# A change to a kernel

A Trainium2 kernel in Tile for eight cores. Each change is traced through the code before it is run; then its result is given, and at the end why.

## The inputs

From the reference program:

~~~python
kernel_name = 'mk_flamingo_gated_d1_seqx_r8_34ac9a'
~~~

The reference program's inputs, by name, type and shape, before any split over the cores:

~~~text
x: bfloat16 [16, 128, 256]
ctx_2048: bfloat16 [16, 128, 256]
g_xattn: bfloat16 [1]
g_ffn: bfloat16 [1]
L0_xattn_ssm_kernel: bfloat16 [16, 256]
L0_xattn_D: bfloat16 [16]
L0_ffn_w_norm: bfloat16 [256]
L0_ffn_w_router: bfloat16 [256, 32]
L0_ffn_w_gate: bfloat16 [32, 256, 176]
L0_ffn_w_up: bfloat16 [32, 256, 176]
L0_ffn_w_down: bfloat16 [32, 176, 256]
L0_ffn_sw_gate: bfloat16 [256, 704]
L0_ffn_sw_up: bfloat16 [256, 704]
L0_ffn_sw_down: bfloat16 [704, 256]
L0_ffn_w_shared_gate: bfloat16 [256, 1]
~~~

## The kernel

This version passes the check below.

~~~python
from concourse import mybir, bass
from concourse.masks import make_identity
BF = mybir.dt.bfloat16
F32 = mybir.dt.float32
F16 = mybir.dt.float16
U16 = mybir.dt.uint16
U8 = mybir.dt.uint8
I32 = mybir.dt.int32
ALU = mybir.AluOpType
ACT = mybir.ActivationFunctionType
ALL = ("core_a", "core_b", "hbm")
FT = [(0, 128), (128, 128), (256, 128), (384, 128), (512, 128), (640, 64)]
def bc(a, dim, n):
    shp = list(a.shape)
    shp[dim] = n
    return a.broadcast_to(shp)
def input_shard_spec():
    return {
        "x": (None, ALL, None),
        "ctx_2048": (None, ALL, None),
        "L0_xattn_ssm_kernel": (ALL, None),
        "L0_xattn_D": (ALL,),
        "L0_ffn_w_gate": (ALL, None, None),
        "L0_ffn_w_up": (ALL, None, None),
        "L0_ffn_w_down": (ALL, None, None),
    }
def kernel(tc, ins, outs):
    nc = tc.nc
    out = outs[0]
    G = [list(range(8))]
    pid = nc.partition_id()
    def kernel(sb, cp, psum_mm, psum_tr, psum_acc, every, mall, yall, fin):
        v, s, g, te, sy = nc.vector, nc.scalar, nc.gpsimd, nc.tensor, nc.sync
        def T(shape, dt=BF, name=None, pool=sb):
            return pool.tile(shape, dt, name=name)
        def mm(name="mm"):
            return psum_mm.tile([128, 512], F32, name=name, tag="mm")
        def tr(shape, dt, name="tr"):
            return psum_tr.tile(shape, dt, name=name, tag="tr")
        def acc(name="acc"):
            return psum_acc.tile([128, 512], F32, name=name, tag="acc")
        rows = lambda a, t: a[:, :, :].rearrange("b r l -> (b r) l")[t * 128:(t + 1) * 128, :]
        rows2 = lambda a: a[:, :, :].rearrange("b r l -> (b r) l").rearrange("(t p) l -> p t l", t=2)
        kp = nc.dram_tensor("kp", [2, 384], BF)
        ka = kp.ap()
        ctx_sb = T([128, 2, 256], name="ctx_sb")
        x_sb = T([128, 2, 256], name="x_sb")
        wz = T([128, 512], name="wz")
        Dsb = T([128, 2], name="Dsb")
        gg = T([128, 2], name="gg")
        Tk = T([128, 2, 256], name="Tk")
        wr = T([128, 2, 33], name="wr")
        wn = T([128, 2], name="wn")
        swg = T([128, 2, 704], name="swg")
        swu = T([128, 2, 704], name="swu")
        swd = T([128, 6, 256], name="swd")
        wg = T([128, 4, 2, 176], name="wg")
        wu = T([128, 4, 2, 176], name="wu")
        wd = T([88, 4, 2, 256], name="wd")
        dum = T([128, 2], F32, name="dum")
        sy.dma_start(out=ctx_sb[:], in_=rows2(ins["ctx_2048"]))
        s.dma_start(out=ka[:, 128:384], in_=ins["L0_xattn_ssm_kernel"][:, :])
        zer = T([2, 128], name="zer")
        v.memset(zer[:], 0.0)
        sy.dma_start(out=x_sb[:], in_=rows2(ins["x"]))
        sy.dma_start(out=ka[:, 0:128], in_=zer[:])
        sy.dma_start(out=Dsb[:], in_=bc(ins["L0_xattn_D"][:].unsqueeze(0), 0, 128))
        sy.dma_start(out=gg[:, 0:1], in_=bc(ins["g_xattn"][:].unsqueeze(0), 0, 128))
        sy.dma_start(out=gg[:, 1:2], in_=bc(ins["g_ffn"][:].unsqueeze(0), 0, 128))
        sy.dma_start(out=Tk[:], in_=bass.AP(tensor=ka.tensor, offset=ka.offset + 1, ap=[[1, 128], [384, 2], [1, 256]]))
        sy.dma_start(out=wr[:, :, 0:32], in_=ins["L0_ffn_w_router"][:, :].rearrange("(k p) e -> p k e", k=2))
        sy.dma_start(out=wr[:, :, 32:33], in_=ins["L0_ffn_w_shared_gate"][:, :].rearrange("(k p) e -> p k e", k=2))
        sy.dma_start(out=wn[:], in_=ins["L0_ffn_w_norm"][:].rearrange("(k p) -> p k", k=2))
        sy.dma_start(out=swg[:], in_=ins["L0_ffn_sw_gate"][:, :].rearrange("(k p) f -> p k f", k=2))
        sy.dma_start(out=swu[:], in_=ins["L0_ffn_sw_up"][:, :].rearrange("(k p) f -> p k f", k=2))
        sd = ins["L0_ffn_sw_down"]
        sy.dma_start(out=swd[:, 0:5, :], in_=sd[0:640, :].rearrange("(k p) d -> p k d", k=5))
        sy.dma_start(out=swd[0:64, 5, :], in_=sd[640:704, :])
        sy.dma_start(out=wg[:], in_=ins["L0_ffn_w_gate"][:, :, :].rearrange("e (k p) f -> p e k f", k=2))
        sy.dma_start(out=wu[:], in_=ins["L0_ffn_w_up"][:, :, :].rearrange("e (k p) f -> p e k f", k=2))
        sy.dma_start(out=wd[:], in_=ins["L0_ffn_w_down"][:, :, :].rearrange("e (k p) d -> p e k d", k=2))
        v.memset(dum[:], 0.0)
        v.memset(wz[:], 0.0)
        s.activation(dum[:], dum[:], ACT.Tanh)
        ident = T([128, 128], name="ident")
        make_identity(nc, ident[:])
        id32 = T([128, 128], F32, name="id32")
        id16 = T([128, 128], F16, name="id16")
        mhalf = T([128, 2], F32, name="mhalf")
        ones = T([128, 128], name="ones")
        TR = T([128, 128], name="TR")
        Z = T([128, 240], name="Z")
        anti = T([128, 128], name="anti")
        av32 = T([128, 128], F32, name="av32")
        sel = lambda o, i, pat, base, cm: g.affine_select(out=o, in_=i, pattern=pat, compare_op=ALU.is_ge, fill=0.0, base=base, channel_multiplier=cm)
        v.memset(ones[:], 1.0)
        v.memset(av32[:], 1.0 / 256)
        v.memset(anti[:], 0.0)
        v.memset(mhalf[:], -0.5)
        v.tensor_copy(id32[:], ident[:])
        v.tensor_copy(id16[:], ident[:])
        g.affine_select(out=anti[:], in_=anti[:], compare_op=ALU.not_equal, fill=1.0, base=-127, pattern=[[1, 128]], channel_multiplier=1)
        iota16 = T([128, 128, 14], name="iota16")
        g.iota(iota16[:], pattern=[[1, 128], [0, 14]], base=1, channel_multiplier=0, allow_small_or_imprecise_dtypes=True)
        iop = T([128, 1], F32, name="iop")
        g.iota(iop[:], pattern=[[0, 1]], base=1, channel_multiplier=1, allow_small_or_imprecise_dtypes=True)
        rst = T([128, 4, 16], name="rst")
        v.memset(rst[:], 1.0)
        v.memset(rst[:, :, 0:1], 0.0)
        v.memset(Z[:, 0:112], 0.0)
        v.memset(Z[:, 128:240], 1.0)
        def warm(n):
            w = mm("wps")
            for i in range(n):
                te.matmul(w[:], wz[:, 0:128], wz[:], start=True, stop=True)
        warm(4)
        tg = T([128, 2], F32, name="tg")
        crev = T([128, 2, 256], name="crev")
        ca = T([128, 2, 256], name="ca")
        cb = T([128, 2, 256], name="cb")
        kab = [[T([128, 2, 16, 16], name=f"k{w}_{t}") for t in range(2)] for w in range(3)]
        kT2, ka2, kb2 = kab
        for t in range(2):
            c0 = ctx_sb[:, t, 127:128]
            rv = bass.AP(tensor=c0.tensor, offset=c0.offset, ap=[list(c0.ap[0]), [128, 2], [-1, 128]])
            v.tensor_copy(crev[:, t].rearrange("p (a c) -> p a c", a=2), rv)
        v.tensor_scalar(ca[:].bitcast(U16), crev[:].bitcast(U16), 0xFFE0, None, ALU.bitwise_and)
        v.tensor_tensor(cb[:], crev[:], ca[:], ALU.subtract)
        for n, (t, w) in enumerate(((0, 0), (0, 1), (0, 2), (1, 0), (1, 2), (1, 1))):
            pool_, tag_ = ((psum_tr, "tr"), (psum_tr, "tr"), (psum_acc, "acc"), (psum_acc, "acc"), (psum_mm, "mm"), (psum_mm, "mm"))[n]
            pk = pool_.tile([128, 256], BF, name="kT", tag=tag_)
            for lb in range(2):
                te.transpose(pk[:, lb * 128:(lb + 1) * 128], (crev, ca, cb)[w][:, t, lb * 128:(lb + 1) * 128], ident[:])
            src = bc(pk[:].rearrange("p (b j) -> p b j", j=8).unsqueeze(2), 2, 2)
            s.activation(kab[w][t][:].rearrange("p l b (u j) -> p (l b) u j", u=2), src, ACT.Copy, scale=0.25)
            if n == 2:
                s.activation(tg[:], gg[:], ACT.Tanh)
        warm(7)
        st = T([128, 2, 6], F32, name="st")
        mv = T([128, 2, 2], F32, name="mv")
        rt = T([128, 2], F32, name="rt")
        AD = T([128, 2, 128], F16, name="AD")
        for t in range(2):
            v.bn_stats(st[:, t, :], x_sb[:, t, :])
        for t in range(2):
            v.bn_aggr(mv[:, t, :], st[:, t, :])
        v.tensor_scalar(rt[:], mv[:, :, 1], 1e-5, None, ALU.add)
        g.tensor_scalar(AD[:, 0, :], anti[:], Dsb[:, 0:1], None, ALU.mult)
        g.tensor_tensor(rt[:], rt[:], mhalf[:], ALU.pow)
        g.tensor_scalar(AD[:, 1, :], anti[:], Dsb[:, 1:2], None, ALU.mult)
        kv = [[[T([128, 16, 8, 8], F16, name=f"kv{t}{lb}{w}") for w in range(2)] for lb in range(2)] for t in range(2)]
        def mkkv(eng, t, lb, w):
            in0 = bc(kT2[t][:, lb, :, 0:8].unsqueeze(2), 2, 8)
            b0 = (ka2, kb2)[w][t][:, lb, :, 0:8]
            in1 = bass.AP(tensor=b0.tensor, offset=b0.offset, ap=[list(b0.ap[0]), [16, 16], [1, 8], [1, 8]])
            eng.tensor_tensor(kv[t][lb][w][:], in0, in1, ALU.mult)
        TA = T([128, 2, 128], F16, name="TA")
        q = [T([128, 256], F32, name=f"q{t}") for t in range(2)]
        qT2 = [T([128, 2, 16, 16], F32, name=f"qT2_{t}") for t in range(2)]
        pq = [None, None]
        def mkqn(t):
            s.activation(q[t][:], x_sb[:, t, :], ACT.Identity, scale=rt[:, t:t + 1], bias=qb[:, t:t + 1])
        def mkq(t):
            pq[t] = tr([128, 256], F32, "qT")
            for lb in range(2):
                te.transpose(pq[t][:, lb * 128:(lb + 1) * 128], q[t][:, lb * 128:(lb + 1) * 128], id32[:])
            src = bc(pq[t][:].rearrange("p (b j) -> p b j", j=8).unsqueeze(2), 2, 2)
            s.copy(qT2[t][:].rearrange("p l b (u j) -> p (l b) u j", u=2), src)
        qb = T([128, 2], F32, name="qb")
        wnf = T([128, 2], F32, name="wnf")
        mkkv(v, 0, 0, 0)
        mkkv(v, 0, 0, 1)
        v.tensor_scalar(rt[:], rt[:], tg[:, 0:1], 16.0, ALU.mult, ALU.mult)
        v.scalar_tensor_tensor(qb[:], mv[:, :, 0], -1.0, rt[:], ALU.mult, ALU.mult)
        v.tensor_tensor(TA[:], Tk[:, :, 0:128], AD[:], ALU.add)
        mkqn(0)
        mkkv(g, 1, 0, 1)
        mkkv(g, 1, 1, 1)
        mkkv(v, 0, 1, 0)
        mkkv(v, 0, 1, 1)
        mkkv(v, 1, 0, 0)
        v.tensor_scalar(wnf[:], wn[:], (1 + 1e-6) ** -0.5, None, ALU.mult)
        x1T = [acc(f"x1T{t}") for t in range(2)]
        prod = [[T([128, 8, 128], F32, name=f"prod{t}{lo}") for lo in range(2)] for t in range(2)]
        pad = [[T([128, 4, 128], F32, name=f"pad{t}{lo}") for lo in range(2)] for t in range(2)]
        Cs = {}
        def cmm(t, lo, h):
            Cs[t, lo, h] = C = mm("C")
            kvh = lambda lb, w: kv[t][lb][w][:].rearrange("p (b h) d j -> p b h (d j)", h=2)[:, :, h, :]
            Cv = C[:].rearrange("p (b c) -> p b c", b=8)
            terms = [(TA[:, h, :], lo, w) for w in range(2)]
            if lo == 1:
                terms = [(Tk[:, h, 128:256], 0, w) for w in range(2)] + terms
            for i, (st_, lb, w) in enumerate(terms):
                te.matmul(Cv, st_, kvh(lb, w), start=(i == 0), stop=(i == len(terms) - 1))
        def cprod(t, lo, h):
            C = Cs[t, lo, h]
            b0 = qT2[t][:, lo, h, 0:8]
            qv = bass.AP(tensor=b0.tensor, offset=b0.offset, ap=[list(b0.ap[0]), [32, 8], [1, 8], [1, 8]])
            pv = prod[t][lo][:].rearrange("p d (b h j) -> p b h d j", b=8, h=2)[:, :, h]
            v.tensor_tensor(pv, C[:].rearrange("p (b d j) -> p b d j", b=8, d=8), qv, ALU.mult)
        def conv(t, lo, h):
            cmm(t, lo, h)
            cprod(t, lo, h)
        def fold(eng, t, lo, h):
            hv = lambda a: a.rearrange("p d (b h j) -> p d b h j", b=8, h=2)[:, :, :, h]
            eng.tensor_tensor(hv(pad[t][lo][:]), hv(prod[t][lo][:, 0:4]), hv(prod[t][lo][:, 4:8]), ALU.add)
        def fold2(eng, t, lo):
            eng.tensor_tensor(pad[t][lo][:, 0:2], pad[t][lo][:, 0:2], pad[t][lo][:, 2:4], ALU.add)
        def dsum(t, lo):
            if (t, lo) in ((0, 0), (1, 1)):
                for k in range(2):
                    te.matmul(x1T[t][:, k * 128:(k + 1) * 128], x_sb[:, t, k * 128:(k + 1) * 128], ident[:], start=(k == 0), stop=False)
            nd = 4 if (t, lo) == (0, 1) else 2
            for d in range(nd):
                te.matmul(x1T[t][:, lo * 128:(lo + 1) * 128], id32[:], pad[t][lo][:, d, :], start=False, stop=(d == nd - 1 and lo != t))
        wr32 = T([128, 2, 33], F32, name="wr32")
        wrc = T([128, 2, 33], F32, name="wrc")
        cmm(0, 0, 0)
        mkq(0)
        mkqn(1)
        cmm(0, 0, 1)
        cprod(0, 0, 0)
        fold(g, 0, 0, 0)
        cprod(0, 0, 1)
        fold(g, 0, 0, 1)
        fold2(g, 0, 0)
        for k in range(2):
            s.activation(wr32[:, k, :], wr[:, k, :], ACT.Copy, scale=wnf[:, k:k + 1])
        mkkv(v, 1, 1, 0)
        cmm(0, 1, 0)
        cmm(0, 1, 1)
        mkq(1)
        cprod(0, 1, 0)
        fold(g, 0, 1, 0)
        cprod(0, 1, 1)
        fold(g, 0, 1, 1)
        conv(1, 0, 0)
        fold(g, 1, 0, 0)
        conv(1, 0, 1)
        fold(g, 1, 0, 1)
        fold2(g, 1, 0)
        conv(1, 1, 0)
        conv(1, 1, 1)
        fold(v, 1, 1, 0)
        fold(v, 1, 1, 1)
        fold2(v, 1, 1)
        dsum(0, 0)
        dsum(0, 1)
        wm = tr([128, 512], F32, "wm")
        for k in range(2):
            te.matmul(wm[:, 0:33], av32[:], wr32[:, k, :], start=(k == 0), stop=(k == 1))
        v.tensor_tensor(wrc[:], wr32[:], bc(wm[:, 0:33].unsqueeze(1), 1, 2), ALU.subtract)
        sel(TR[:], ones[:], [[1, 128]], 0, -1)
        v.tensor_copy(Z[:, 112:128], TR[:, bass.ds(pid * 16, 16)])
        x1s = [T([128, 256], F32, name=f"x1s{t}") for t in range(2)]
        xT = [T([128, 256], F32, name=f"xT{t}") for t in range(2)]
        lg = [None, None]
        st2 = T([128, 2, 6], F32, name="st2")
        mv2 = T([128, 2, 2], F32, name="mv2")
        rr = [T([128, 1], F32, name=f"rr{t}") for t in range(2)]
        xh = [T([128, 256], F16, name=f"xh{t}") for t in range(2)]
        m8 = [T([128, 8], F32, name=f"m8_{t}") for t in range(2)]
        nm = [T([128, 1], F32, name=f"nm{t}") for t in range(2)]
        mask = [T([128, 32], name=f"mask{t}") for t in range(2)]
        rp = T([128, 2, 32], F32, name="rp")
        lgs = [T([128, 1], F32, name=f"lgs{t}") for t in range(2)]
        x1 = [None, None]
        def xback(t):
            x1[t] = mm("x1")
            for k in range(2):
                te.transpose(x1[t][:, k * 128:(k + 1) * 128], xT[t][:, k * 128:(k + 1) * 128], id32[:])
        def logits(t):
            lg[t] = tr([128, 512], F32, "lg")
            for k in range(2):
                te.matmul(lg[t][:, 0:33], xT[t][:, k * 128:(k + 1) * 128], wrc[:, k, :], start=(k == 0), stop=(k == 1))
        def stats(t):
            v.bn_stats(st2[:, t, :], x1[t][:, 0:256])
            v.bn_aggr(mv2[:, t, :], st2[:, t, :])
            v.tensor_scalar(rr[t][:], mv2[:, t, 1:2], 1e-11 / (1 + 1e-6), None, ALU.add)
            g.tensor_tensor(rr[t][:], rr[t][:], mhalf[:, 0:1], ALU.pow)
        def bcast(dst, src, sem):
            inc = cp.remote_dma_broadcast_einops(dst[:], src[:], remote_sem=cp.sems[sem], repeat="R (b r) l -> S (R r) b l", sizes={"b": 8, "r": 16})
            cp.wait_inc(cp.sems[sem], inc, acquire=[dst[:]])
        def topk(t):
            l32 = lg[t][:, 0:32]
            v.max(m8[t][:], l32)
            v.memset(m8[t][:, 4:8], 3.0e38)
            v.match_replace(rp[:, t, :], m8[t][:], l32, 3.2e38)
            v.tensor_scalar(mask[t][:], rp[:, t, :], 3.1e38, None, ALU.is_ge)
        nb = T([128, 1], F32, name="nb")
        def norm(t):
            if t == 0:
                v.tensor_scalar(xh[t][:], x1[t][:, 0:256], mv2[:, t, 0:1], rr[t][:, 0:1], ALU.subtract, ALU.mult)
                return
            s.activation(xh[t][:], x1[t][:, 0:256], ACT.Identity, scale=rr[t][:, 0:1], bias=nb[:, 0:1])
        def negmax(t):
            v.tensor_scalar(nm[t][:], m8[t][:, 0:1], rr[t][:, 0:1], -1.0, ALU.mult, ALU.mult)
        ex = T([128, 2, 32], F32, name="ex")
        es = T([128, 2], F32, name="es")
        gs = T([128, 2], F32, name="gs")
        px = [None, None]
        xnT = [T([128, 2, 128], F16, name=f"xnT{t}") for t in range(2)]
        def expo(t):
            s.activation(ex[:, t, :], lg[t][:, 0:32], ACT.Exp, scale=rr[t][:, 0:1], bias=nm[t][:, 0:1], accum_out=es[:, t:t + 1])
            s.copy(lgs[t][:], lg[t][:, 32:33])
        def xntr(t):
            px[t] = psum_mm.tile([128, 2, 128], F16, name="xnTp", tag="mm")
            for k in range(2):
                te.transpose(px[t][:, k, :], xh[t][:, k * 128:(k + 1) * 128], id16[:])
        hs = [[T([128, 2, 128], name=f"hs{t}{fp}") for fp in range(3)] for t in range(2)]
        gu = {}
        def up(t, fp):
            gu[t, fp] = G_ = mm("gu")
            for i in range(2):
                f0, fs = FT[fp * 2 + i]
                for w, wt_ in enumerate((swg, swu)):
                    o = (w * 2 + i) * 128
                    for k in range(2):
                        te.matmul(G_[0:fs, o:o + 128], wt_[:, k, f0:f0 + fs], xnT[t][:, k, :], start=(k == 0), stop=(k == 1))
        def act(t, fp):
            G_ = gu[t, fp]
            sg = sb.tile([128, 256], BF, name="sg", tag="sg", bufs=3)
            hv = hs[t][fp][:].rearrange("p i c -> p (i c)")
            for r0, r1, c1 in ([(0, 128, 256)] if fp < 2 else [(0, 64, 256), (64, 128, 128)]):
                s.activation(sg[r0:r1, 0:c1], G_[r0:r1, 0:c1], ACT.Silu)
            for r0, r1, c1 in ([(0, 128, 256)] if fp < 2 else [(0, 64, 256), (64, 128, 128)]):
                v.tensor_tensor(hv[r0:r1, 0:c1], G_[r0:r1, 256:256 + c1], sg[r0:r1, 0:c1], ALU.mult)
        s.copy(xT[0][:], x1T[0][:, 0:256])
        dsum(1, 1)
        dsum(1, 0)
        s.copy(xT[1][:], x1T[1][:, 0:256])
        logits(0)
        xback(0)
        logits(1)
        xback(1)
        v.max(m8[0][:], lg[0][:, 0:32])
        v.memset(m8[0][:, 4:8], 3.0e38)
        v.bn_stats(st2[:, 0, :], x1[0][:, 0:256])
        v.match_replace(rp[:, 0, :], m8[0][:], lg[0][:, 0:32], 3.2e38)
        v.bn_aggr(mv2[:, 0, :], st2[:, 0, :])
        v.tensor_scalar(mask[0][:], rp[:, 0, :], 3.1e38, None, ALU.is_ge)
        v.tensor_scalar(rr[0][:], mv2[:, 0, 1:2], 1e-11 / (1 + 1e-6), None, ALU.add)
        g.tensor_tensor(rr[0][:], rr[0][:], mhalf[:, 0:1], ALU.pow)
        bcast(mall[0], mask[0], 0)
        topk(1)
        bcast(mall[1], mask[1], 1)
        s.copy(x1s[0][:], x1[0][:, 0:256])
        warm(5)
        norm(0)
        bcast(every[0], xh[0], 2)
        stats(1)
        g.tensor_scalar(nb[:], mv2[:, 1, 0:1], rr[1][:, 0:1], -1.0, ALU.mult, ALU.mult)
        negmax(0)
        expo(0)
        norm(1)
        bcast(every[1], xh[1], 3)
        s.copy(x1s[1][:], x1[1][:, 0:256])
        M2 = T([128, 4, 16], name="M2")
        I2 = T([128, 4, 16], name="I2")
        for t in range(2):
            v.tensor_copy(M2[:, :, t * 8:(t + 1) * 8], mall[t][:, :, bass.ds(pid * 4, 4)].rearrange("p b e -> p e b"))
        fl = lambda a: a[:].rearrange("p a b -> p (a b)")
        v.tensor_tensor_scan(fl(I2), fl(rst), fl(M2), 0.0, ALU.mult, ALU.add)
        negmax(1)
        expo(1)
        pw = T([128, 2, 4, 8, 2], name="pw")
        po = acc("po")
        for t in range(2):
            for b in range(8):
                te.matmul(po[:, t * 32:t * 32 + 32], Z[:, 112 - 16 * b:240 - 16 * b], mall[t][:, b, :], start=(t == 0 and b == 0), stop=False)
        for b in range(8):
            te.matmul(po[:, 32:64], ones[:], mall[0][:, b, :], start=False, stop=(b == 7))
        pp = acc("pp")
        pos = pp[:, 0:64].rearrange("p (e b) -> p e b", b=16)
        te.matmul(pos, TR[:], M2[:], start=True, stop=False)
        te.matmul(pos[:, :, 1:16], ones[:], I2[:, :, 0:15], start=False, stop=True)
        posx = T([128, 16, 4], name="posx")
        v.scalar_tensor_tensor(posx[:].rearrange("p b e -> p e b"), pos, 200.0, M2[:], ALU.min, ALU.mult)
        xntr(0)
        for k in range(2):
            s.activation(xnT[0][:, k, :], px[0][:, k, :], ACT.Copy, scale=wnf[:, k:k + 1])
        up(0, 0)
        xntr(1)
        for k in range(2):
            s.activation(xnT[1][:, k, :], px[1][:, k, :], ACT.Copy, scale=wnf[:, k:k + 1])
        Pt = {}
        xe_ps = [None, None]
        xeT = [[T([128, 2, 128], F16, name=f"xeT{ep}{k}") for k in range(2)] for ep in range(2)]
        def mkP(ep, b0, b1):
            Pt[ep, b0] = P = T([128, 128, b1 - b0, 2], name=f"P{ep}_{b0}")
            in0 = bc(posx[:, b0:b1, ep * 2:ep * 2 + 2].unsqueeze(1), 1, 128)
            v.tensor_tensor(P[:], in0, iota16[:].rearrange("p s (a e) -> p s a e", e=2)[:, :, 0:b1 - b0, :], ALU.is_equal)
            for b in range(b0, b1):
                Pt[ep, b] = P[:, :, b - b0, :]
        def gather(ep, b0, b1):
            if b0 == 0:
                xe_ps[ep] = mm(f"xe{ep}")
            for b in range(b0, b1):
                for k in range(2):
                    te.matmul(xe_ps[ep][:, k * 256:(k + 1) * 256].rearrange("p (s e) -> p s e", e=2), every[b // 8][:, b % 8, k * 128:(k + 1) * 128], Pt[ep, b], start=(b == 0 and k == 0), stop=(b == 12 and k == 1))
        def rest():
            with tc.If(need < 128):
                for ep in range(2):
                    mkP(ep, 13, 16)
                for ep in range(2):
                    gather(ep, 13, 16)
        def xevac(ep):
            s.activation(xeT[ep][0][:], xe_ps[ep][:, 0:256].rearrange("p (s e) -> p e s", e=2), ACT.Copy, scale=wnf[:, 0:1])
            v.tensor_scalar(xeT[ep][1][:], xe_ps[ep][:, 256:512].rearrange("p (s e) -> p e s", e=2), wnf[:, 1:2], None, ALU.mult)
        re_ = lambda a: a.rearrange("p (R e) -> p R e", e=4)
        for t in range(2):
            v.scalar_tensor_tensor(pw[:, 0, :, :, t].rearrange("p e R -> p R e"), re_(po[:, t * 32:t * 32 + 32]), 200.0, re_(mask[t][:]), ALU.min, ALU.mult)
        mkP(0, 0, 4)
        v.reciprocal(es[:], es[:])
        for t in range(2):
            v.tensor_scalar(pw[:, 1, :, :, t].rearrange("p e R -> p R e"), ex[:, t, :].rearrange("p (R e) -> p R e", e=4), es[:, t:t + 1], tg[:, 1:2], ALU.mult, ALU.mult)
        cnt = T([128, 1], I32, name="cnt")
        v.tensor_reduce(cnt[96:128, :], pos[96:128, :, 12], axis=mybir.AxisListType.X, op=ALU.min)
        up(0, 1)
        pT_ps = tr([128, 128], BF, "pT")
        te.transpose(pT_ps[:], pw[:].rearrange("p i e R t -> p (i e R t)"), ident[:])
        pT8 = T([64, 128], U8, name="pT8")
        wT = T([128, 128], name="wT")
        s.copy(pT8[:], pT_ps[0:64, :])
        s.copy(wT[64:128, :], pT_ps[64:128, :])
        pd = nc.dram_tensor("pd", [64, 128], U8)
        wdr = nc.dram_tensor("wdr", [64, 128], BF)
        pda, wda = pd.ap(), wdr.ap()
        sy.dma_start(out=pda[:, :], in_=pT8[:])
        s.dma_start(out=wda[:, :], in_=wT[64:128, :])
        s.activation(dum[:], dum[:], ACT.Silu)
        pB, wB = [None] * 4, [None] * 4
        def rowload(dst, a, e):
            w = dst is wB
            dst[e] = sb.tile([128, 8, 2, 128], BF if w else U8, name="wB" if w else "pB", tag="wB" if w else "pB", bufs=3)
            sy.dma_start(out=dst[e][:].rearrange("p R t k -> p (R t k)"), in_=bass.AP(tensor=a.tensor, offset=a.offset + e * 2048, ap=[[0, 128], [1, 2048]]))
        for dst, a, e in ((pB, pda, 0), (pB, pda, 3), (wB, wda, 0), (wB, wda, 3), (pB, pda, 1), (wB, wda, 1)):
            rowload(dst, a, e)
        mkP(0, 4, 9)
        mkP(0, 9, 13)
        mkP(1, 0, 1)
        gather(0, 0, 12)
        gather(1, 0, 1)
        need = nc.values_load(cnt[127:128, 0:1], engines=[mybir.EngineType.PE, mybir.EngineType.DVE])
        rest()
        act(0, 0)
        gather(0, 12, 13)
        xevac(0)
        mkP(1, 1, 7)
        act(0, 1)
        up(0, 2)
        mkP(1, 7, 13)
        r1 = T([128, 2], F32, name="r1")
        b1 = T([128, 2], F32, name="b1")
        b2 = T([128, 2], F32, name="b2")
        gl = T([128, 2], F32, name="gl")
        base = [T([128, 256], F32, name=f"base{t}") for t in range(2)]
        g.tensor_scalar(r1[:], mv2[:, :, 1], 1e-5, None, ALU.add)
        g.tensor_tensor(r1[:], r1[:], mhalf[:], ALU.pow)
        g.tensor_scalar(b1[:], r1[:], tg[:, 1:2], None, ALU.mult)
        g.tensor_tensor(b2[:], b1[:], mv2[:, :, 0], ALU.mult)
        g.tensor_scalar(b2[:], b2[:], -1.0, None, ALU.mult)
        g.tensor_scalar(b1[:], b1[:], 1.0, None, ALU.add)
        for t in range(2):
            g.tensor_scalar(gl[:, t:t + 1], lgs[t][:], rr[t][:, 0:1], None, ALU.mult)
        s.activation(gs[:], gl[:], ACT.Tanh, scale=0.5)
        g.tensor_scalar(gs[:], gs[:], 0.5, 0.5, ALU.mult, ALU.add)
        g.tensor_scalar(gs[:], gs[:], tg[:, 1:2], None, ALU.mult)
        y = [T([128, 256], name=f"y{e}") for e in range(4)]
        incy = [None] * 4
        gue = [None] * 4
        he = [None] * 4
        shp = [acc(f"shp{t}") for t in range(2)]
        def sdown(t):
            for fi, (f0, fs) in enumerate(FT):
                te.matmul(shp[t][:, 0:256], hs[t][fi // 2][0:fs, fi % 2, :], swd[0:fs, fi, :], start=(fi == 0), stop=(fi == 5))
        def addbase(t):
            v.scalar_tensor_tensor(base[t][:], shp[t][:, 0:256], gs[:, t:t + 1], base[t][:], ALU.mult, ALU.add)
        def eup(e):
            gue[e] = mm("gue")
            for w, wt_ in enumerate((wg, wu)):
                for ft in range(2):
                    for k in range(2):
                        o = (w * 2 + ft) * 128
                        te.matmul(gue[e][0:88, o:o + 128], wt_[:, e, k, ft * 88:(ft + 1) * 88], xeT[e // 2][k][:, e % 2, :], start=(k == 0), stop=(k == 1))
        def eact(e):
            sge = sb.tile([88, 256], BF, name="sge", tag="sge", bufs=2)
            he[e] = sb.tile([88, 256], BF, name="he", tag="he", bufs=2)
            s.activation(sge[:], gue[e][0:88, 0:256], ACT.Silu)
            v.tensor_tensor(he[e][:], gue[e][0:88, 256:512], sge[:], ALU.mult)
        def edown(e):
            yp = mm("yp")
            for ft in range(2):
                te.matmul(yp[:, 0:256], he[e][:, ft * 128:(ft + 1) * 128], wd[:, e, ft, :], start=(ft == 0), stop=(ft == 1))
            s.copy(y[e][:], yp[:, 0:256])
            incy[e] = cp.remote_dma_broadcast_einops(yall[e][:], y[e][:], remote_sem=cp.sems[4 + e], repeat="R p f -> S p R f")
            cp.wait_inc(cp.sems[4 + e], incy[e], acquire=[yall[e][:]])
        PT = [T([128, 8, 2, 128], name=f"PT{e}") for e in range(4)]
        def mkPT(e, part=0):
            if e < 3:
                v.scalar_tensor_tensor(PT[e][:], pB[e][:], iop[:, 0:1], wB[e][:], ALU.is_equal, ALU.mult)
            elif part == 0:
                g.tensor_scalar(PT[e][:], pB[e][:], iop[:, 0:1], None, ALU.is_equal)
            else:
                g.tensor_tensor(PT[e][:], PT[e][:], wB[e][:], ALU.mult)
        def combine(e, t):
            for R in range(8):
                te.matmul(op[t][:, 0:256], PT[e][:, R, t, :], yall[e][:, R, :], start=(e == 0 and R == 0), stop=(e == 3 and R == 7))
        def finish(t):
            res = T([128, 256], name=f"res{t}")
            v.tensor_tensor(res[:], op[t][:, 0:256], base[t][:], ALU.add)
            incf = cp.remote_dma_broadcast_einops(fin[t][:], res[:], remote_sem=cp.sems[8 + t], repeat="R (b r) l -> S (R r) b l", sizes={"b": 8, "r": 16})
            cp.wait_inc(cp.sems[8 + t], incf, acquire=[fin[t][:]])
            sy.dma_start(out=out[t * 8:(t + 1) * 8, :, :].rearrange("b p l -> p b l"), in_=fin[t][:])
        eup(0)
        eact(0)
        act(0, 2)
        gather(1, 1, 7)
        up(1, 0)
        eup(1)
        eact(1)
        act(1, 0)
        mkPT(0)
        rowload(pB, pda, 2)
        rowload(wB, wda, 2)
        gather(1, 7, 13)
        up(1, 1)
        mkPT(3, 0)
        edown(0)
        edown(1)
        mkPT(3, 1)
        xevac(1)
        act(1, 1)
        up(1, 2)
        mkPT(1)
        eup(2)
        eact(2)
        eup(3)
        eact(3)
        act(1, 2)
        mkPT(2)
        sdown(0)
        op = [tr([128, 512], F32, f"op{t}") for t in range(2)]
        combine(0, 0)
        edown(2)
        edown(3)
        for t in range(2):
            s.activation(base[t][:], x1s[t][:], ACT.Identity, scale=b1[:, t:t + 1], bias=b2[:, t:t + 1])
        addbase(0)
        combine(0, 1)
        combine(1, 0)
        combine(1, 1)
        sdown(1)
        addbase(1)
        combine(2, 0)
        combine(3, 0)
        finish(0)
        combine(2, 1)
        combine(3, 1)
        finish(1)
    with tc.sbuf_pool(name="sb", bufs=1) as sb, tc.psum_pool(name="pmm", bufs=4) as psum_mm, tc.psum_pool(name="ptr", bufs=2) as psum_tr, tc.psum_pool(name="pacc", bufs=2) as psum_acc:
        every = [sb.tile([128, 8, 256], F16, name=f"every{t}") for t in range(2)]
        mall = [sb.tile([128, 8, 32], BF, name=f"mall{t}") for t in range(2)]
        yall = [sb.tile([128, 8, 256], BF, name=f"yall{e}") for e in range(4)]
        fin = [sb.tile([128, 8, 256], BF, name=f"fin{t}") for t in range(2)]
        with tc.collective(replica_groups=G, shared_outs=[a[:] for a in every + mall + yall + fin], sems=10) as cp:
            with tc.manual_schedule():
                kernel(sb, cp, psum_mm, psum_tr, psum_acc, every, mall, yall, fin)
~~~

## The check

Each version is built for the chip and then run in the instruction-level simulator with its race detector on. The run must end, and the outputs must be finite and agree with the reference within bounds. A version can fail by a data race, a semaphore race, a deadlock, NaN or inf, wrong values, a read of memory that it has not written, or a refusal by the build. The simulator fills memory that was never written with NaN and refuses most reads of bytes that still belong to an earlier tile. Tile gives a tile its slot at its first write; tiles of one tag take their slots in the order in which the code first writes them, while other ready work may be reordered; a deadlock over slots is found when the kernel is built. The race detector takes semaphore waits and drains, with what follows from them, as order. Queue order serves between TensorE's matmuls and transposes, except in the row-tile case below; on another engine it does not order a compute instruction's write after an earlier compute instruction's read, whatever the distance. It also counts as data races, when nothing orders them, two engines on one PSUM bank and 32-partition quadrant, reads included; two matmuls from different row tiles of one tiling mode into one bank and quadrant; and two Pool instructions in which different Q7 cores both read or both write the same 16 partitions, the cores being counted from each operand's start partition. A wait on an engine's compute instruction covers its earlier compute instructions. Most reads of SBUF or PSUM bytes last written under another tensor's name are refused, padding included.

## Change 1, to the kernel above

~~~diff
--- before.py
+++ after.py
@@ -303,7 +303,6 @@
         xnT = [T([128, 2, 128], F16, name=f"xnT{t}") for t in range(2)]
         def expo(t):
             s.activation(ex[:, t, :], lg[t][:, 0:32], ACT.Exp, scale=rr[t][:, 0:1], bias=nm[t][:, 0:1], accum_out=es[:, t:t + 1])
-            s.copy(lgs[t][:], lg[t][:, 32:33])
         def xntr(t):
             px[t] = psum_mm.tile([128, 2, 128], F16, name="xnTp", tag="mm")
             for k in range(2):
@@ -352,10 +351,6 @@
         stats(1)
         g.tensor_scalar(nb[:], mv2[:, 1, 0:1], rr[1][:, 0:1], -1.0, ALU.mult, ALU.mult)
         negmax(0)
-        expo(0)
-        norm(1)
-        bcast(every[1], xh[1], 3)
-        s.copy(x1s[1][:], x1[1][:, 0:256])
         M2 = T([128, 4, 16], name="M2")
         I2 = T([128, 4, 16], name="I2")
         for t in range(2):
@@ -363,27 +358,29 @@
         fl = lambda a: a[:].rearrange("p a b -> p (a b)")
         v.tensor_tensor_scan(fl(I2), fl(rst), fl(M2), 0.0, ALU.mult, ALU.add)
         negmax(1)
-        expo(1)
         pw = T([128, 2, 4, 8, 2], name="pw")
         po = acc("po")
-        for t in range(2):
+        def pomm(t):
             for b in range(8):
                 te.matmul(po[:, t * 32:t * 32 + 32], Z[:, 112 - 16 * b:240 - 16 * b], mall[t][:, b, :], start=(t == 0 and b == 0), stop=False)
+        pomm(0)
+        xntr(0)
+        for k in range(2):
+            s.activation(xnT[0][:, k, :], px[0][:, k, :], ACT.Copy, scale=wnf[:, k:k + 1])
+        expo(0)
+        expo(1)
+        norm(1)
+        bcast(every[1], xh[1], 3)
+        pomm(1)
         for b in range(8):
             te.matmul(po[:, 32:64], ones[:], mall[0][:, b, :], start=False, stop=(b == 7))
+        up(0, 0)
         pp = acc("pp")
         pos = pp[:, 0:64].rearrange("p (e b) -> p e b", b=16)
         te.matmul(pos, TR[:], M2[:], start=True, stop=False)
         te.matmul(pos[:, :, 1:16], ones[:], I2[:, :, 0:15], start=False, stop=True)
         posx = T([128, 16, 4], name="posx")
         v.scalar_tensor_tensor(posx[:].rearrange("p b e -> p e b"), pos, 200.0, M2[:], ALU.min, ALU.mult)
-        xntr(0)
-        for k in range(2):
-            s.activation(xnT[0][:, k, :], px[0][:, k, :], ACT.Copy, scale=wnf[:, k:k + 1])
-        up(0, 0)
-        xntr(1)
-        for k in range(2):
-            s.activation(xnT[1][:, k, :], px[1][:, k, :], ACT.Copy, scale=wnf[:, k:k + 1])
         Pt = {}
         xe_ps = [None, None]
         xeT = [[T([128, 2, 128], F16, name=f"xeT{ep}{k}") for k in range(2)] for ep in range(2)]
@@ -412,14 +409,19 @@
         for t in range(2):
             v.scalar_tensor_tensor(pw[:, 0, :, :, t].rearrange("p e R -> p R e"), re_(po[:, t * 32:t * 32 + 32]), 200.0, re_(mask[t][:]), ALU.min, ALU.mult)
         mkP(0, 0, 4)
+        warm(4)
+        gather(0, 0, 4)
+        xntr(1)
+        for k in range(2):
+            s.activation(xnT[1][:, k, :], px[1][:, k, :], ACT.Copy, scale=wnf[:, k:k + 1])
         v.reciprocal(es[:], es[:])
         for t in range(2):
             v.tensor_scalar(pw[:, 1, :, :, t].rearrange("p e R -> p R e"), ex[:, t, :].rearrange("p (R e) -> p R e", e=4), es[:, t:t + 1], tg[:, 1:2], ALU.mult, ALU.mult)
         cnt = T([128, 1], I32, name="cnt")
         v.tensor_reduce(cnt[96:128, :], pos[96:128, :, 12], axis=mybir.AxisListType.X, op=ALU.min)
-        up(0, 1)
         pT_ps = tr([128, 128], BF, "pT")
         te.transpose(pT_ps[:], pw[:].rearrange("p i e R t -> p (i e R t)"), ident[:])
+        up(0, 1)
         pT8 = T([64, 128], U8, name="pT8")
         wT = T([128, 128], name="wT")
         s.copy(pT8[:], pT_ps[0:64, :])
@@ -429,6 +431,9 @@
         pda, wda = pd.ap(), wdr.ap()
         sy.dma_start(out=pda[:, :], in_=pT8[:])
         s.dma_start(out=wda[:, :], in_=wT[64:128, :])
+        for t in range(2):
+            s.copy(lgs[t][:], lg[t][:, 32:33])
+        s.copy(x1s[1][:], x1[1][:, 0:256])
         s.activation(dum[:], dum[:], ACT.Silu)
         pB, wB = [None] * 4, [None] * 4
         def rowload(dst, a, e):
@@ -440,7 +445,7 @@
         mkP(0, 4, 9)
         mkP(0, 9, 13)
         mkP(1, 0, 1)
-        gather(0, 0, 12)
+        gather(0, 4, 12)
         gather(1, 0, 1)
         need = nc.values_load(cnt[127:128, 0:1], engines=[mybir.EngineType.PE, mybir.EngineType.DVE])
         rest()
~~~

### Trace

1. Hunks in order.
 - `expo` loses `s.copy(lgs[t][:], lg[t][:, 32:33])`, touching tag "tr" tiles lg0 and lg1.
 - `expo(0)`, `norm(1)`, the `every[1]` broadcast and the `x1s[1]` copy leave their old place.
 - `po` matmuls become `pomm(t)`; `xntr(0)`, the `xnT[0]` copies, both `expo` calls, `norm(1)` and the broadcast sit between the halves; `up(0, 0)` precedes `pp`.
 - `warm(4)`, `gather(0, 0, 4)` and `xntr(1)` follow `mkP(0, 0, 4)`; `up(0, 1)` follows the `pT_ps` transpose.
 - The `lgs` copies and `x1s[1]` copy now follow the two copies out of `pT_ps` and the DMA starts.
 - `gather(0, 0, 12)` becomes `gather(0, 4, 12)`.

2. Is `po` still one correct accumulation? `start=(t == 0 and b == 0)` is true once, in `pomm(0)`. The Trainium skill's PSUM page says a first matmul clears the bits of its own bank only. `xntr(0)` writes a different live tile, hence a different bank. `pomm(1)` finds columns 32:64 clear, overwrites, then adds; the ones-matmuls end with stop at b=7. Sums are unchanged.

3. Does splitting the gather lose or restart a sum? The first call has b0=0, allocates `xe_ps[0]`, and starts at b=0, k=0; k=1 at b=0 overwrites cleared columns 256:512. b=3 is its last. The second call has b0=4, so no new tile and no start; b=4..11 follow, and b=12 comes in `gather(0, 12, 13)`. `Pt[0,0..3]` come from `mkP(0, 0, 4)`, written just above. `warm(4)` uses a tile of its own. Closed.

4. Are the moved operands written first? `xh[0]` comes from `norm(0)`; `nm[0]`, `nm[1]` come from `negmax` before both `expo` calls; `nb` is written before `norm(1)`. `es` and `ex` are both filled before `v.reciprocal(es[:], es[:])`. `xh[1]` precedes `xntr(1)`. `lgs` is read much later by `gl`. Data flow is sound.

5. Tag "mm" has four slots. x1[1] now lives until the late `x1s[1]` copy. Order: x1[0], x1[1], wps, xnTp0, gu(0,0), wps, xe0, xnTp1, gu(0,1), xe1. At `warm(4)` x1[1], gu00 and wps are live, with xnTp0 evacuated. At `xntr(1)`: x1[1], gu00, xe0, xnTp1, four. The ACT copies free xnTp1, so `up(0, 1)` gets a slot: x1[1], gu00, xe0, gu01. `gather(1, 0, 1)` then needs x1[1] freed by the `x1s[1]` copy, which is written before it. This count fits in code order, provided ACT reaches that copy.

6. Tag "acc" has two slots: `po` and `pp` take those of x1T[0] and x1T[1], both evacuated by the `xT` copies. `shp` comes far later. No problem.

7. Tag "tr" has two slots by `tc.psum_pool(name="ptr", bufs=2)`. Its tiles in write order are kT, kT, qT0, qT1, wm, lg0, lg1, pT, op0, op1. When lg1 is written, wm has been read out, so lg0 and lg1 occupy both slots. Which lines free one for pT? All readers of lg0 or lg1 must finish: `max`, `match_replace`, the Exp, and the column-32 copy. Before the change the copies sat in `expo`, ahead of pT.

8. Now the code has `te.transpose(pT_ps[:], ...)`, then `s.copy(pT8[:], pT_ps[0:64, :])` and `s.copy(wT[64:128, :], ...)`, and only then `s.copy(lgs[t][:], lg[t][:, 32:33])` for t=0 and 1. Both lg tiles remain live at the transpose. The transpose waits for a lg release; the release waits for an `lgs` copy on ACT; that copy is behind `s.copy(pT8)` on the same queue; and `s.copy(pT8)` waits for the transpose. The Trainium skill's PSUM page states that ScalarE's queue is strict FIFO, so the copy cannot pass the blocked one at run time.

9. Could the builder lift the ready `lgs` copies ahead of `pT8`? A reordering scheduler could, since they do not depend on `pT8` or the transpose. The body however runs inside `with tc.manual_schedule():`, whose name says the written order is kept; its implementation is not printed. Every other slot use in the "mm" and "acc" counts fits written order. Under written order the cycle is closed regardless of timing.

10. Weighing: sums, data flow, "mm" and "acc" close. The slot cycle on "tr" is met at pT's first write, before any value can be wrong, and holds on every written-order schedule. The forecast is a deadlock over slots, likely reported by the build; the remaining doubt is whether manual scheduling permits reordering on ACT.

Verdict before the run: it deadlocks (chance of passing: 13 in 100).

### Result

The version deadlocked.

~~~text
concourse.bass_interp.DeadlockException: Deadlock detected!
Tile pT_548 (needed by I-549, InstMatmult from kernel.py::423) is waiting for a slot of tag 'tr' of pool 'ptr' (bufs=2); all of that tag's slots are held by lg_416, lg_422.
If the tiles on a line above must be live at the same time, raise bufs= for their tag or give some of them another tag.
Core 0, ins I-551, InstMatmult from kernel.py::319 deadlocked waiting for instruction I-549, InstMatmult from kernel.py::423 to start in instruction I-551
Core 0, ins I-552, InstMatmult from kernel.py::319 deadlocked waiting for instruction I-551, InstMatmult from kernel.py::319 to start in instruction I-552
Core 0, ins I-553, InstMatmult from kernel.py::319 deadlocked waiting for instruction I-552, InstMatmult from kernel.py::319 to start in instruction I-553
Core 0, ins I-556, InstMatmult from kernel.py::319 deadlocked waiting for instruction I-552, InstMatmult from kernels/tile_own_d
~~~

## Trying a fix

Steps 7 and 8 found this fault. The message's pT_548 is the transpose target at line 423, and lg_416 and lg_422 are the two "tr" holders whose `lgs` copies come too late. A repair must put both column-32 reads ahead of pT's first write, which keeps bufs=2.

~~~diff
--- before.py
+++ after.py
@@ -420,4 +420,6 @@
         cnt = T([128, 1], I32, name="cnt")
         v.tensor_reduce(cnt[96:128, :], pos[96:128, :, 12], axis=mybir.AxisListType.X, op=ALU.min)
+        for t in range(2):
+            s.copy(lgs[t][:], lg[t][:, 32:33])
         pT_ps = tr([128, 128], BF, "pT")
         te.transpose(pT_ps[:], pw[:].rearrange("p i e R t -> p (i e R t)"), ident[:])
@@ -432,6 +434,4 @@
         sy.dma_start(out=pda[:, :], in_=pT8[:])
         s.dma_start(out=wda[:, :], in_=wT[64:128, :])
-        for t in range(2):
-            s.copy(lgs[t][:], lg[t][:, 32:33])
         s.copy(x1s[1][:], x1[1][:, 0:256])
         s.activation(dum[:], dum[:], ACT.Silu)
~~~

Both `lgs` copies need the finished logits and nothing from the transpose, and now stand before the transpose and the ACT copies that wait for it, so lg0 and lg1 are released first. A hidden risk is tag "mm": x1[1], gu00, xe0 and gu01 fill its four slots before xe1. The `x1s[1]` copy is written before xe1's first matmul and waits only for work ahead of it, so that count closes too. A pass is likely. Chance of passing: 90 in 100.

The patched version passed the check.

The run confirms that moving the `lgs` copies ahead of the pT transpose cures the fault; the patched version was not run on a chip. It gives up running both copies behind the `pT8` and `wT` copies; the rest of the change stays. Back in `expo` is another place. The try's "must put both column-32 reads ahead" is too strong: pT needs one slot, so releasing one `lg` tile suffices by the slot count. No run tried that.

## Why change 1 failed

A slot is free only after its tile's last access, here a read, and where no other slot of the tag can come free, that reader must not stand on an in-order engine behind work that waits for the slot. This follows from the pool's slot count, the order kept under `tc.manual_schedule()` and ScalarE's FIFO queue. Before the change the `lgs` copies stood in `expo`, ahead of the pT transpose and the copies out of it.

On a chip. The build stops while the instructions are being ordered, so no program exists and nothing reaches a chip.

The trace in hindsight. The forecast was right. Steps 7 and 8 decided it. Step 5's four at `xntr(1)` rightly leaves out the new `warm(4)` tile: nothing reads that tile, so its slot is free once its matmuls are over. Step 9 rested on the name `tc.manual_schedule()`, whose body is not printed; the result settles that the `lgs` copies were not lifted ahead. The patched version settles that the `mm` and `acc` counts of steps 5 and 6 build.

To carry over. When a change moves the last read of a pool tile later on an engine's queue, check whether an earlier instruction on that queue depends on a new tile of the same tag that needs the slot that read would free.
